# A change to a kernel

A Trainium2 kernel in raw Bass. Each change is traced through the code before it is run; then its result is given, and at the end why.

## The kernel

This version passes the check below. Parts that the changes do not touch are left out, as marked.

~~~python
from contextlib import ExitStack
import concourse.bass as bass
from concourse import mybir
ALU = mybir.AluOpType
ACT = mybir.ActivationFunctionType
F32 = mybir.dt.float32
BF16 = mybir.dt.bfloat16
I32 = mybir.dt.int32
AX_X = mybir.AxisListType.X
P = 128
GROUP = 4
GT = GROUP * P
D = 256
DC = D // P
E = 8
HID = 512
HC = HID // P
H = 8
DK = 128
DV = 64
TAPS = 4
QKV = 2 * H + H * DV // P
VC = H * DV // P
SMALL = E + 2 * H
NEG = -30000.0
LN_EPS = 1e-5
L2_EPS = 1e-6
RMS_EPS = 1e-5
LANES = 4
# ... lines 30 to 35 stand in the diff
    shape[axis] = n
    return ap.to_broadcast(shape)
def col(t, i):
    return t[:, bass.ds(i, 1)]
def build(nc, x, Wq, Wk, Wv, cq, ck, cv, Wb, Wa, A_log, dt_bias, Wg, norm_w, Wo, Wr, W1, b1, W2, b2, out):
    B, T, _ = x.shape
    N = B * T
    NT = N // P
    NG = N // GT
    MT = 2 * NT + E
    xf = x.rearrange("b t d -> (b t) d")
# ... lines 47 to 54 stand in the diff
    with ExitStack() as ctx:
        def sb(name, shape, dt=F32):
            return ctx.enter_context(nc.sbuf_tensor(name, shape, dt))
        keep = {
            "ident": sb("ident", [P, P]), "tri_q": sb("tri_q", [P, CT]), "tri_gt": sb("tri_gt", [P, P]),
            "ones": sb("ones", [P, P]),
            "slot": sb("slot", [P, NT, 2], I32),
            "wtop": sb("wtop", [P, NT, 2]),
            "tile_expert": sb("tile_expert", [1, MT], I32),
            "tile_row": sb("tile_row", [1, MT], I32),
        }
        attention_params = {
            "wqkv": sb("att_wqkv", [P, DC, QKV * P]), "wg": sb("att_wg", [P, DC, H * DV]), "wo": sb("att_wo", [P, VC, D]),
            "cw": sb("att_cw", [P, QKV, TAPS]), "nw": sb("att_nw", [P, 1]),
            "loaded": ctx.enter_context(nc.semaphore("att_params")),
# ... lines 70 to 79 left out
        with ExitStack() as expert_ctx:
            def load(name, shape, source):
                return (expert_ctx.enter_context(nc.sbuf_tensor("moe_" + name, shape, F32)), source,
                        expert_ctx.enter_context(nc.semaphore("moe_loaded_" + name)))
# ... lines 84 to 87 left out
                load("b2b", [P, E, D], b2.rearrange("(o e) n -> o e n", o=1).to_broadcast([P, E, D])),
            )
            norm_and_route(nc, keep, dims, xf, Wr, Wb, Wa, A_log, dt_bias, xn_d, xnT_d, ids_d, stat_d, expert_params)
            experts(nc, keep, dims, expert_params, xn_d, ids_d, yg_d, attention_sources, attention_params["loaded"])
        attention(nc, keep, dims, attention_params, len(attention_sources), xf, xnT_d, yg_d, stat_d, of)
def norm_and_route(nc, keep, dims, xf, Wr, Wb, Wa, A_log, dt_bias, xn_d, xnT_d, ids_d, stat_d, expert_params):
    B, T, N, NT, NG, MT = dims
    ident, tri_q, tri_gt, ones = keep["ident"], keep["tri_q"], keep["tri_gt"], keep["ones"]
    slot, wtop, tile_expert, tile_row = keep["slot"], keep["wtop"], keep["tile_expert"], keep["tile_row"]
    NI = NG // 2
    TI = 2 * GROUP
    CHOOSE, PLACE = 12, 6
    with ExitStack() as ctx:
        def sb(name, shape, dt=F32):
# ... lines 102 to 108 stand in the diff
        tri_lt = sb("tri_lt", [P, P]); tri_le = sb("tri_le", [P, P])
        x_in = sb("x_in", [P, 2, GROUP, D])
        xn = sb("xn", [P, 2, GROUP, D])
        xnT = sb("xnT", [P, 2, DC, GT])
        bnst = sb("bnst", [P, 2, GROUP, 6]); mv = sb("mv", [P, 2, GROUP, 2])
        var_eps = sb("var_eps", [P, 2, GROUP]); rstd = sb("rstd", [P, 2, GROUP])
        std = sb("std", [P, 2, GROUP]); sharp = sb("sharp", [P, GROUP])
        lg = sb("lg", [P, NT, SMALL])
        psT = ctx.enter_context(nc.psum_tensor("route_psT", [P, 2, DC, GT], F32))
        psL = ctx.enter_context(nc.psum_tensor("route_psL", [P, 2, 512], F32))
        psR = ctx.enter_context(nc.psum_tensor("route_psR", [P, 2, 512], F32))
        others, marked, place, picked = (sb(n, [P, TI, E]) for n in ("others", "marked", "place", "picked"))
        first_hot = sb("first_hot", [P, NT, E]); second_hot = sb("second_hot", [P, NT, E])
# ... lines 122 to 150 stand in the diff
            sp.dma_start(w_small[:, :, 0:E], Wr.rearrange("(c p) e -> p c e", p=P)).then_inc(params, 16)
            sp.dma_start(w_small[:, :, E:E + H], Wb.rearrange("(c p) e -> p c e", p=P)).then_inc(params, 16)
            sp.dma_start(w_small[:, :, E + H:SMALL], Wa.rearrange("(c p) e -> p c e", p=P)).then_inc(params, 16)
            sp.dma_start(alog[:, :], A_log.rearrange("(a h) -> a h", a=1).to_broadcast([P, H])).then_inc(params, 16)
            sp.dma_start(dtb[:, :], dt_bias.rearrange("(a h) -> a h", a=1).to_broadcast([P, H])).then_inc(params, 16)
            with sp.Fori(0, NG // 2) as i:
                for par in range(2):
                    g = 2 * i + par
                    sp.wait_ge(xn_made, 4 * g + 4)
                    for l in range(LANES):
# ... lines 161 to 171 stand in the diff
                               pattern=[[1, P]], channel_multiplier=-1).then_inc(consts, 1)
            pool.affine_select(out=tri_lt[:, :], in_=ones[:, :], compare_op=ALU.is_gt, fill=0.0, base=0,
                               pattern=[[1, P]], channel_multiplier=-1).then_inc(consts, 1)
# ... lines 175 to 187 stand in the diff
                if l + 1 < LANES:
                    pool.memset(tri_le[r, CT * l + CT:P], 0.0).then_inc(consts, 1)
                if l:
# ... lines 191 to 199 stand in the diff
                    if not (isinstance(q, int) and q == 0):
# ... lines 201 to 217 stand in the diff
        def _(dve):
            dve.sem_inc(xn_made, 2 * GROUP)
            dve.sem_inc(lg_done, 2)
            dve.sem_inc(xnT_done, 4)
            V = nc.vector
            def normalise(i, par):
                g = 2 * i + par
                dve.wait_ge(x_loaded[par], 16 * LANES * i + 16 * LANES)
                for a in range(GROUP):
                    nc.vector.bn_stats(bnst[:, par, a], x_in[:, par, a]).then_inc(bn_done, 1)
                for a in range(GROUP):
                    dve.wait_ge(bn_done, 4 * g + a + 1)
                    dve.sem_inc(passed, 1)
                    nc.vector.bn_aggr(mv[:, par, a], bnst[:, par, a]).then_inc(aggr_done, 1)
                dve.wait_ge(aggr_done, 4 * g + 4)
                nc.vector.tensor_scalar(var_eps[:, par], mv[:, par, :, 1], LN_EPS, None, ALU.add).then_inc(ve_done, 1)
            def scale(i, par):
# ... lines 235 to 241 left out
                V.tensor_scalar(sharp[:, :], sharp[:, :], -0.5, 1.5, ALU.mult, ALU.add).then_inc(rstd_done, 1)
# ... lines 243 to 255 left out
            def logits(i, par):
                g = 2 * i + par
                dve.wait_ge(lg_mm, g + 1)
                nc.vector.tensor_scalar(lg[:, bass.ds(4 * g, GROUP), :], psL[:, par, 0:GROUP * SMALL].rearrange("p (a s) -> p a s", a=GROUP),
                                        1.0, None, ALU.mult).then_inc(lg_done, 1)
            rw = bc(rank_w[:, :], 1, TI)
            def choose_two(i):
                n = [0]
                def link(ins):
                    n[0] += 1
                    ins.then_inc(choose, 1)
                    dve.wait_ge(choose, CHOOSE * i + n[0])
                dve.wait_ge(lg_done, 2 * i + 4)
                dve.sem_inc(passed, 1)
                logit = lg[:, bass.ds(TI * i, TI), 0:E]
                for hot, top, source in ((first_hot, top1, logit), (second_hot, top2, others[:, :, :])):
                    best = top[:, bass.ds(TI * i, TI)]
                    mine = hot[:, bass.ds(TI * i, TI), :]
                    link(V.tensor_reduce(best, source, op=ALU.max, axis=AX_X))
                    link(V.tensor_tensor(marked[:, :, :], source, bc(best, 2, E), op=ALU.is_equal))
                    link(V.tensor_tensor(marked[:, :, :], marked[:, :, :], rw, op=ALU.mult))
                    link(V.tensor_reduce(pick[:, :], marked[:, :, :], op=ALU.max, axis=AX_X))
                    link(V.tensor_tensor(mine, marked[:, :, :], bc(pick[:, :], 2, E), op=ALU.is_equal))
                    if hot is first_hot:
                        link(V.scalar_tensor_tensor(out=others[:, :, :], in0=mine, scalar=-3.0e38, in1=logit, op0=ALU.mult, op1=ALU.add))
                link(V.tensor_tensor(picked[:, :, :], first_hot[:, bass.ds(TI * i, TI), :], second_hot[:, bass.ds(TI * i, TI), :], op=ALU.add))
                assert n[0] == CHOOSE
            def place_two(i):
                n = [0]
                def link(ins):
                    n[0] += 1
                    ins.then_inc(placed, 1)
                    dve.wait_ge(placed, PLACE * i + n[0])
                dve.wait_ge(ranked, i + 1)
                link(V.tensor_tensor(place[:, :, :], psR[:, 0, 0:TI * E].rearrange("p (t e) -> p t e", e=E), bc(taken[:, :], 1, TI), op=ALU.add))
                link(V.tensor_tensor(taken[:, :], psR[:, 1, 0:E], taken[:, :], op=ALU.add))
                these = bass.ds(TI * i, TI)
# ... lines 293 to 295 left out
                for k, work in enumerate((marked, others)):
                    V.tensor_reduce(spot[:, these, k], work[:, :, :], op=ALU.add, axis=AX_X).then_inc(placed, 1)
                dve.wait_ge(placed, PLACE * i + 6)
                V.tensor_copy(where[:, these, :], spot[:, these, :]).then_inc(located, 1)
                dve.wait_ge(located, i + 1)
                assert n[0] + 4 == PLACE
            normalise(0, 0)
            dve.wait_ge(consts, NCONST)
            V.tensor_copy(taken[:, :], region[:, :]).then_inc(passed, 1)
# ... lines 305 to 315 left out
                logits(i - 1, 1)
                choose_two(i - 1)
                scale(i, 1)
                place_two(i - 1)
            columns(NI - 1, 1)
            logits(NI - 1, 0)
            logits(NI - 1, 1)
            choose_two(NI - 1)
            place_two(NI - 1)
            n = [0]
            def link(ins):
                n[0] += 1
                ins.then_inc(step, 1)
# ... lines 329 to 334 stand in the diff
            link(V.tensor_scalar(tot[:, :], tot[:, :], float(P - 1), None, ALU.add))
            link(V.tensor_copy(e8i[:, :], tot[:, :]))
            link(V.tensor_scalar(e8i[:, :], e8i[:, :], 7, None, ALU.arith_shift_right))
# ... lines 338 to 344 stand in the diff
            link(V.tensor_copy(tile_expert[0:1, :], jsum[0:1, :]))
# ... lines 346 to 351 stand in the diff
            for k, hot in enumerate((first_hot, second_hot)):
                link(V.tensor_tensor(big[k][:, :, :], hot[:, :, :], bc(base[:, :], 1, NT), op=ALU.mult))
                link(V.tensor_reduce(r1[k][:, :], big[k][:, :, :], op=ALU.add, axis=AX_X))
                link(V.tensor_tensor(r1[k][:, :], spot[:, :, k], r1[k][:, :], op=ALU.add))
                link(V.tensor_copy(slot[:, :, k], r1[k][:, :]))
            dve.wait_ge(a_step, 1)
            link(V.tensor_scalar(total[:, :], second[:, :], 1.0, None, ALU.add))
            link(V.reciprocal(weight[:, :], total[:, :]))
            link(V.tensor_copy(wtop[:, :, 0], weight[:, :]))
            link(V.tensor_tensor(wtop[:, :, 1], weight[:, :], second[:, :], op=ALU.mult))
            a_in, u, s, s2, acc, ab, pos = big
            link(V.tensor_tensor(a_in[:, :, :], lg[:, :, E + H:SMALL], bc(dtb[:, :], 1, NT), op=ALU.add))
            link(V.tensor_scalar(ab[:, :, :], a_in[:, :, :], -1.0, None, ALU.mult))
# ... lines 365 to 367 left out
            link(V.tensor_scalar(s[:, :, :], u[:, :, :], 2.0, None, ALU.add))
# ... lines 369 to 371 left out
            link(V.tensor_scalar(acc[:, :, :], s2[:, :, :], 1.0 / 17, 1.0 / 15, ALU.mult, ALU.add))
            for k in (13, 11, 9, 7, 5, 3, 1):
                link(V.tensor_tensor(acc[:, :, :], acc[:, :, :], s2[:, :, :], op=ALU.mult))
                link(V.tensor_scalar(acc[:, :, :], acc[:, :, :], 1.0 / k, None, ALU.add))
            link(V.tensor_tensor(acc[:, :, :], acc[:, :, :], s[:, :, :], op=ALU.mult))
            link(V.tensor_scalar(a_in[:, :, :], a_in[:, :, :], 0.0, None, ALU.max))
            link(V.scalar_tensor_tensor(out=acc[:, :, :], in0=acc[:, :, :], scalar=2.0, in1=a_in[:, :, :], op0=ALU.mult, op1=ALU.add))
            link(V.scalar_tensor_tensor(out=stat[:, :, 1, :], in0=acc[:, :, :], scalar=-1.0, in1=bc(expa[:, :], 1, NT), op0=ALU.mult, op1=ALU.mult))
            g_at = n[0]
            link(V.tensor_scalar(pos[:, :, :], pos[:, :, :], 1.0, None, ALU.add))
# ... lines 382 to 386 left out
        def _(act):
# ... lines 388 to 391 left out
            def store(i, par, more):
                g = 2 * i + par
                act.wait_ge(xn_made, 4 * g + 12)
                act.dma_start(xn_v[g] if isinstance(g, int) else xn_v[bass.ds(g, 1)].rearrange("o p a d -> (o p) a d"), xn[:, par]).then_inc(rows_stored[par], 16)
# ... lines 396 to 401 left out
                act.dma_start(xnT_d[:, :, bass.ds(g * GT, GT)], xnT[:, par]).then_inc(cols_stored[par], 16)
# ... lines 403 to 416 left out
            for k in range(2 + LANES):
                act.wait_ge(mm_step, 1 + k)
                src = (psR[:, 0], psR[:, 1], psL[:, 0], psL[:, 1], psT[:, 0, 0], psT[:, 0, 1])[k]
                nc.scalar.activation(stat[:, :, 2 + k, :], src[:, 0:NT * H].rearrange("p (t h) -> p t h", h=H), ACT.Exp).then_inc(a_step, 1)
            act.wait_ge(step, counts["end"])
            act.wait_ge(a_step, 6 + LANES)
            act.dma_start(stat_d, stat[:, :, :, :]).then_inc(stat_stored, 16)
            act.wait_ge(stat_stored, 16)
# ... lines 425 to 429 left out
        def _(pe):
            pe.sem_inc(tr_done, 2)
            for par in range(2):
                pe.sem_inc(rows_stored[par], 16)
            for par in range(2):
                pe.sem_inc(cols_stored[par], 16)
            pe.wait_ge(params, 80)
            pe.wait_ge(consts, NCONST)
            def columns_logits(i, par):
# ... lines 439 to 441 left out
                for c in range(DC):
                    for a in range(GROUP):
                        last = nc.tensor.transpose(psT[:, par, c, :].rearrange("p (l a t) -> p a l t", l=LANES, a=GROUP)[:, a],
# ... lines 445 to 448 left out
                for a in range(GROUP):
                    for c in range(DC):
                        for l in range(LANES):
# ... lines 452 to 455 left out
            def rank(i):
                pe.wait_ge(choose, CHOOSE * i + CHOOSE)
                mk = picked[:, :, :].rearrange("p t e -> p (t e)")
                nc.tensor.matmul(psR[:, 0, 0:TI * E], tri_lt[:, :], mk, start=True, stop=False)
                for d in range(1, TI):
                    nc.tensor.matmul(psR[:, 0, d * E:TI * E], ones[:, :], mk[:, 0:(TI - d) * E], start=False, stop=(d == TI - 1))
                for t in range(TI):
                    last = nc.tensor.matmul(psR[:, 1, 0:E], ones[:, :], mk[:, t * E:(t + 1) * E], start=(t == 0), stop=(t == TI - 1))
                last.then_inc(ranked, 1)
            columns_logits(0, 0)
            columns_logits(0, 1)
            with pe.Fori(1, NI) as i:
                columns_logits(i, 0)
                rank(i - 1)
                columns_logits(i, 1)
            rank(NI - 1)
            pe.wait_ge(step, counts["g"])
            for dst, tri in ((psR[:, 0], tri_le), (psR[:, 1], tri_gt)):
                nc.tensor.matmul(dst[:, 0:NT * H], tri[:, :], stat[:, :, 1, :], start=True, stop=True).then_inc(mm_step, 1)
            for l, dst in enumerate((psL[:, 0], psL[:, 1], psT[:, 0, 0], psT[:, 0, 1])):
                r = slice(CT * l, CT * l + CT)
                nc.tensor.matmul(dst[:, 0:NT * H], ones[r, :], stat[r, :, 1, :], start=True, stop=True, tile_position=(CT * l, 0)).then_inc(mm_step, 1)
# ... lines 478 to 484 stand in the diff
        def pair(name):
            return [ctx.enter_context(nc.psum_tensor(f"moe_{name}{i}", [P, 512], F32)) for i in range(2)]
# ... lines 487 to 493 stand in the diff
        psX, psHT, psY = pair("psX"), pair("psHT"), pair("psY")
        ids_loaded = [sem(f"ids_loaded{i}") for i in range(2)]
        passed, b1_turned, b1_kept = sem("passed"), sem("b1_turned"), sem("b1_kept")
        x_loaded = [sem(f"tile_loaded{i}") for i in range(2)]
        y_stored = [sem(f"y_stored{i}") for i in range(2)]
        xtr, xT_done, w1_copied, h_mm, hT_done, y_mm, y_done = (
            sem(n) for n in ("xtr", "xT_done", "w1_copied", "h_mm", "hT_done", "y_mm", "y_done"))
        block = ctx.enter_context(nc.Block())
        yg_v = yg_d.rearrange("(t p) d -> t p d", p=P)
        def tile_slots(eng, t):
            where = tile_row[0:1, t:t + 1] if isinstance(t, int) else tile_row[0:1, bass.ds(t, 1)]
            return bass.ds(eng.value_load(where, min_val=0, max_val=last_row), P)
        def before(q, par):
            return (q, 0) if par else (q - 1, 1)
        def after(q, par):
            return (q + 1, 0) if par else (q, 1)
        def steps(eng, step):
            step(None, (0, 0), None)
            step((0, 0), (0, 1), None)
            step((0, 1), (1, 0), (0, 0))
            step((1, 0), (1, 1), (0, 1))
            with eng.Fori(1, MT // 2 - 1) as i:
                for tile in ((i, 1), (i + 1, 0)):
                    step(tile, after(*tile), before(*tile))
            last = (MT // 2 - 1, 1)
            step(last, None, before(*last))
            step(None, None, last)
# ... lines 521 to 527 stand in the diff
                sp.dma_start(tile, source).then_inc(attention_loaded, 16)
            with sp.Fori(1, MT // 2) as q:
                for par in range(2):
                    sp.wait_ge(x_loaded[par], 16 * q)
                    load_ids(q, par)
        @block.gpsimd
        def _(pool):
            def gather(q, par):
                pool.wait_ge(ids_loaded[par], 16 * q + 16)
                pool.wait_ge(xtr, 2 * q + par + 1)
                pool.sem_inc(passed, 1)
                pool.indirect_dma_start(xt[:, par], None, xn_d[:, :], bass.IndirectOffsetOnAxis(ap=ids[:, par, 0:1], axis=0)).then_inc(x_loaded[par], 16)
            def store(q, par):
                t = 2 * q + par
                pool.wait_ge(y_done, t + 3)
                pool.sem_inc(passed, 1)
                pool.dma_start(yg_v[bass.ds(t, 1)].rearrange("o p d -> (o p) d"), y[:, par]).then_inc(y_stored[par], 16)
            for q in range(2):
                for par in range(2):
                    gather(q, par)
            with pool.Fori(2, MT // 2) as q:
                for par in range(2):
                    gather(q, par)
                    store(q - 2, par)
            for q in (MT // 2 - 2, MT // 2 - 1):
                for par in range(2):
                    store(q, par)
            for par in range(2):
                pool.wait_ge(y_stored[par], 8 * MT)
        @block.scalar
        def _(act):
            act.sem_inc(xT_done, 2)
            act.sem_inc(hT_done, 2)
# ... lines 561 to 563 left out
            def step(cur, nxt, prev):
# ... lines 565 to 570 left out
                if cur:
                    q, par = cur
                    t = 2 * q + par
                    e = act.value_load(tile_expert[0:1, t:t + 1] if isinstance(t, int) else tile_expert[0:1, bass.ds(t, 1)], min_val=0, max_val=E - 1)
                    act.wait_ge(h_mm, t + 3)
                    act.wait_ge(y_mm, t + 1)
                    for c in range(HC):
                        last = nc.scalar.activation(hT[:, par, c], psHT[par][:, c * P:(c + 1) * P], ACT.Relu, bias=b1T[:, bass.ds(e * HC + c, 1)])
# ... lines 579 to 581 left out
        def _(dve):
            dve.sem_inc(w1_copied, 2)
            dve.sem_inc(y_done, 2)
            for w in (w1_loaded, b2_loaded):
                dve.wait_ge(w, 16)
            def step(cur, nxt, prev):
                if nxt:
                    q, par = nxt
                    t = 2 * q + par
                    e = dve.value_load(tile_expert[0:1, t:t + 1] if isinstance(t, int) else tile_expert[0:1, bass.ds(t, 1)], min_val=0, max_val=E - 1)
                    dve.wait_ge(h_mm, t + 1)
                    nc.vector.tensor_copy(w1s[:, par], w1[:, bass.ds(e, 1)].rearrange("p o c n -> p (o c) n")).then_inc(w1_copied, 1)
                if prev:
                    q, par = prev
                    t = 2 * q + par
                    e = dve.value_load(tile_expert[0:1, t:t + 1] if isinstance(t, int) else tile_expert[0:1, bass.ds(t, 1)], min_val=0, max_val=E - 1)
# ... lines 598 to 600 left out
                    nc.vector.tensor_tensor(y[:, par], psY[par][:, 0:D], b2b[:, bass.ds(e, 1), :].rearrange("p o n -> p (o n)"), op=ALU.add).then_inc(y_done, 1)
            steps(dve, step)
        @block.tensor
        def _(pe):
            for s in (xtr, h_mm, y_mm):
                pe.sem_inc(s, 2)
# ... lines 607 to 610 left out
            def expert(t):
                return pe.value_load(tile_expert[0:1, t:t + 1] if isinstance(t, int) else tile_expert[0:1, bass.ds(t, 1)], min_val=0, max_val=E - 1)
            def step(cur, nxt, prev):
                if nxt:
                    q, par = nxt
                    t = 2 * q + par
                    pe.wait_ge(x_loaded[par], 16 * q + 16)
                    pe.wait_ge(xT_done, t + 1)
                    for c in range(DC):
                        last = nc.tensor.transpose(psX[par][:, c * P:(c + 1) * P], xt[:, par, c * P:(c + 1) * P], ident[:, :])
# ... lines 621 to 632 left out
                if prev:
# ... lines 634 to 638 left out
                    for c in range(HC):
                        last = nc.tensor.matmul(psY[par][:, 0:D], hT[:, par, c], w2[:, bass.ds(e, 1), c].rearrange("p o n -> p (o n)"),
# ... lines 641 to 644 left out
def attention(nc, keep, dims, loaded_params, NPARAM, xf, xnT_d, yg_d, stat_d, of):
    B, T, N, NT, NG, MT = dims
# ... lines 647 to 654 left out
    DONE = 16 * LANES
    assert U == 32 and CT == 32 and B == LANES and T == NG * LT
    with ExitStack() as ctx:
        def sb(name, shape, dt=F32):
            return ctx.enter_context(nc.sbuf_tensor("att_" + name, shape, dt))
# ... lines 660 to 663 left out
        xt = sb("xt", [P, DC, GT])
        kT = sb("kT", [P, 2, H, GT]); qT = sb("qT", [P, H, GT]); vc = sb("vc", [P, VC, GT]); cv = sb("cv", [P, 2, 2, GT]); sq = sb("sq", [P, 2, GT])
        tails = sb("tails", [P, QKV, LANES, 3]); corr = sb("corr", [P, QKV, LANES, 3]); ctmp = sb("ctmp", [P, QKV, LANES, 3])
        gate = sb("gate", [P, GROUP, HV])
        mst = sb("mst", [P, 2, GROUP, NSTAT, H]); wt = sb("wt", [P, GROUP, 2]); sidx = sb("sidx", [P, GROUP, 2], I32)
# ... lines 669 to 674 left out
        S = sb("S", [P, LANES, HV]); Sd = sb("Sd", [P, LANES, HV])
        passing = sb("passing", [P, 2, HV]); ks, osq = passing[:, 0], passing[:, 1]
        R = sb("R", [P, HV]); W = sb("W", [P, H, LANES, DV])
# ... lines 678 to 696 left out
        consts = ctx.enter_context(nc.semaphore("att_consts"))
# ... lines 698 to 700 left out
        passed = ctx.enter_context(nc.semaphore("att_passed"))
        masks = ctx.enter_context(nc.semaphore("att_masks"))
        NCONST = 11
        def credits(eng, which):
            for n in names[which].split():
                eng.sem_inc(s[n], CREDIT)
# ... lines 707 to 709 left out
        def apart(eng):
            eng.sem_inc(passed, 1)
# ... lines 712 to 723 left out
        def by_lane(ap):
            return ap.rearrange("p (l t) -> p l t", l=LANES)
        def pair_by_lane(ap):
            return ap.rearrange("p h (l t) -> p h l t", l=LANES)
# ... lines 728 to 750 left out
        x_v = xf.rearrange("(l g a t) d -> l g t a d", l=LANES, a=GROUP, t=CT)
        out_v = of.rearrange("(l n t) d -> l n t d", l=LANES, t=CT)
        @block.sync
        def _(sp):
            def load_columns(m):
                wait(sp, "proj_ready", PAIRS * m)
                wait(sp, "gate_ready", GROUP * m)
                sp.dma_start(xt[:, :, :], xnT_d[:, :, bass.ds(m * GT, GT)]).then_inc(xt_loaded, 16)
            def load_stats(m, par):
                wait(sp, "ktok_done", 2 * GROUP * (m - 1))
                wait(sp, "t2_done", GROUP * (m - 1))
                wait(sp, "ks_scaled", GROUP * (m - 1))
                wait(sp, "sd_done", GROUP * (m - 1))
                sp.dma_start(mst[:, par], stat_d[:, bass.ds(m * GROUP, GROUP), :, :]).then_inc(mst_loaded, 16)
            def load_rows(m):
                wait(sp, "fin_done", GROUP * m)
                for q in out_stored:
                    sp.wait_ge(q, 2 * DONE * m + DONE)
                for l in range(LANES):
                    sp.dma_start(xr[lane_rows(l), :, :], x_v[l, bass.ds(m, 1)].rearrange("o t a d -> (o t) a d")).then_inc(xr_loaded, 16)
            def store(m, c):
                wait(sp, "fin_done", GROUP * m + c + 1)
                for l in range(LANES):
                    sp.dma_start(out_v[l, bass.ds(GROUP * m + c, 1)].rearrange("o t d -> (o t) d"), xr[lane_rows(l), c, :]).then_inc(out_stored[c % 2], 16)
# ... lines 775 to 784 left out
            sweep(sp, scan, first)
            for q in out_stored:
                sp.wait_ge(q, 2 * DONE * NG + DONE)
        @block.tensor
        def _(pe):
            credits(pe, "tensor")
            pe.wait_ge(params, 16 * NPARAM)
            pe.wait_ge(consts, NCONST)
            pe.wait_ge(masks, 2)
            MM, TR = nc.tensor.matmul, nc.tensor.transpose
            def project(m, j):
# ... lines 796 to 808 left out
                for h in range(2):
                    for c in range(DC):
                        last = MM(pair_bank(j)[:, h, :], wqkv[:, c, (2 * j + h) * P:(2 * j + h + 1) * P], xt[:, c, :], start=(c == 0), stop=(c == DC - 1))
                last.then_inc(s["proj_ready"], 1)
            def project_gate(m, c):
# ... lines 814 to 819 left out
                for d in range(DC):
                    for l in range(LANES):
                        last = MM(token_bank(c)[lane_rows(l), :], xt[:, d, xt_cols(l, c)], wg[:, d, :], start=(d == 0), stop=(d == DC - 1),
                                  tile_position=(0, CT * l))
                last.then_inc(s["gate_ready"], 1)
            def norms(m, i):
# ... lines 826 to 828 left out
                for h in (2 * i, 2 * i + 1):
                    for l in range(LANES):
                        last = MM(norm_bank[lane_rows(l), :], sel[:, CT - h:2 * CT - h], sq[:, h % 2, :].rearrange("p (c l t) -> p l c t", c=GROUP, l=LANES)[:, l],
# ... lines 832 to 841 left out
            def keys(m, par, cp):
                wait(pe, "silu_done", PAIRS * m + KP)
                for i in range(HU):
                    for l in range(LANES):
# ... lines 846 to 848 left out
            def queries(m, par, cp):
                wait(pe, "silu_done", PAIRS * (m + 1))
                wait(pe, "vr_done", GROUP * (m + 1))
                for i in range(HU):
                    for l in range(LANES):
# ... lines 854 to 873 left out
            def read_keys(m, par, c):
# ... lines 875 to 879 left out
                for h in range(H):
                    for l in range(LANES):
# ... lines 882 to 884 left out
            def read_queries(m, c):
                n = GROUP * m + c
                wait(pe, "oT_done", n - 1)
                for h in range(H):
                    for l in range(LANES):
# ... lines 890 to 892 left out
            def solve(m, c):
# ... lines 894 to 897 left out
                for h in range(H):
                    for l in range(LANES):
# ... lines 900 to 917 left out
            def apply_scores(m, par, c):
# ... lines 919 to 921 left out
                for h in range(H):
                    for l in range(LANES):
# ... lines 924 to 1021 left out
        def _(act):
            credits(act, "scalar")
            for q in out_stored:
                act.sem_inc(q, DONE)
# ... lines 1026 to 1036 left out
            def silu(m, par, j):
# ... lines 1038 to 1045 left out
                for h in range(2):
                    last = A(conv_dst(j, par)[:, h, :].rearrange("p (c l t) -> p l c t", c=GROUP, l=LANES),
                             conv(j)[:, h, :].rearrange("p (l c t) -> p l c t", l=LANES, c=GROUP), ACT.Silu)
# ... lines 1049 to 1159 left out
        def _(dve):
            credits(dve, "vector")
            dve.wait_ge(params, 16 * NPARAM)
            dve.wait_ge(consts, NCONST)
            V = nc.vector
            V.tensor_scalar(negb[:, :, :], bc(tri_q[:, :], 1, HU), -1.0, -NEG, ALU.add, ALU.mult).then_inc(masks, 1)
            V.tensor_scalar(wo[:, :, :], wo[:, :, :], nw[:, 0:1], DV ** 0.5, ALU.mult, ALU.mult).then_inc(masks, 1)
            def taps(m, par, j):
# ... lines 1168 to 1170 left out
                for d in range(1, TAPS):
                    for h in range(2):
# ... lines 1173 to 1175 left out
                        V.scalar_tensor_tensor(out=late, in0=by_lane(src[:, h, :])[:, :, 0:LT - d], scalar=cw[:, 2 * j + h, TAPS - 1 - d:TAPS - d],
                                               in1=late, op0=ALU.mult, op1=ALU.add).then_inc(s["tap"], 1)
# ... lines 1178 to 1181 left out
                V.tensor_tensor(head, head, corr[:, 2 * j:2 * j + 2, :, :], op=ALU.add).then_inc(s["taps_done"], 1)
# ... lines 1183 to 1186 left out
            def query_norms(m):
                wait(dve, "norms_mm", GROUP * (m + 1))
                V.tensor_scalar(nq_rows[:, :, :], norm_bank.rearrange("p (c t) -> p c t", c=GROUP), L2_EPS, RMS_EPS * DK * DV,
                                ALU.add, ALU.mult).then_inc(s["norm_read"], 1)
# ... lines 1191 to 1210 left out
            def invert(m, par, others):
                step = [0]
                def link(ins, alone=False):
                    step[0] += 1
                    ins.then_inc(s["elim"], 1)
                    if not alone:
                        next(others, None)
                    wait(dve, "elim", INVERT * m + step[0])
# ... lines 1219 to 1223 left out
                link(V.tensor_scalar(nk_lane[:, :], diagonal, L2_EPS, None, ALU.add), True)
# ... lines 1225 to 1231 left out
                for j in range(1, 31):
# ... lines 1233 to 1235 left out
                    link(V.tensor_tensor(lanes[:, j + 1:32, 0:j], lanes[:, j + 1:32, 0:j], tmp, op=ALU.add))
# ... lines 1237 to 1253 left out
            def apply_state(m, c, two):
# ... lines 1255 to 1259 left out
                V.tensor_tensor(new, pS[:, :, :].rearrange("p b (h l v) -> p (b h) l v", l=2, v=DV), old,
                                op=ALU.add).then_inc(s["s_done" if two else "s_half"], 1)
            def apply_scores(m, c):
# ... lines 1263 to 1266 left out
                V.tensor_tensor(O[:, :], pC[:, 0, :], t2[:, :], op=ALU.add).then_inc(s["o_sum"], 1)
            def expert_rows(m, c):
# ... lines 1269 to 1273 left out
                V.scalar_tensor_tensor(out=xr[:, c, :], in0=yb[:, c, 0, :], scalar=wt[:, c, 0:1], in1=xr[:, c, :], op0=ALU.mult, op1=ALU.add).then_inc(s["acc1_done"], 1)
            def expert_rows_2(m, c):
                n = GROUP * m + c
                wait(dve, "acc1_done", n + 1)
                V.scalar_tensor_tensor(out=xr[:, c, :], in0=yb[:, c, 1, :], scalar=wt[:, c, 1:2], in1=xr[:, c, :], op0=ALU.mult, op1=ALU.add).then_inc(s["acc2_done"], 1)
            def squares_sum(m, c):
# ... lines 1280 to 1282 left out
                V.tensor_reduce(ss[:, :], heads(osq), op=ALU.add, axis=AX_X).then_inc(s["ss_done"], 1)
# ... lines 1284 to 1291 left out
            def out(m, c):
# ... lines 1293 to 1295 left out
                V.tensor_tensor(xr[:, c, :], pE[:, 0:D], xr[:, c, :], op=ALU.add).then_inc(s["fin_done"], 1)
# ... lines 1297 to 1361 left out
        def _(pool):
# ... lines 1363 to 1375 left out
            G.affine_select(out=identb[:, :], in_=identb[:, :], compare_op=ALU.not_equal, fill=1.0, base=0,
                            pattern=[[-1, P]], channel_multiplier=1).then_inc(consts, 1)
            G.wait_ge(consts, NCONST)
            G.wait_ge(params, 16 * NPARAM)
            def tap_weight(d, w):
                return bc(cw[:, :, d:d + 1], 2, LANES).to_broadcast([P, QKV, LANES, w])
            def halo(m, name, a, b, done):
# ... lines 1383 to 1386 left out
                for d in (1, 2):
# ... lines 1388 to 1390 left out
                    last = G.tensor_tensor(corr[:, a:b, :, 0:w], corr[:, a:b, :, 0:w], ctmp[:, a:b, :, 0:w], op=ALU.add)
# ... lines 1392 to 1399 left out
            def gather(m):
                wait(G, "acc2_done", GROUP * m)
                apart(G)
                G.tensor_copy(wt[:, :, :], keep["wtop"][:, bass.ds(GROUP * m, GROUP), :]).then_inc(s["wt_done"], 1)
                G.tensor_copy(sidx[:, :, :], keep["slot"][:, bass.ds(GROUP * m, GROUP), :]).then_inc(s["sidx_done"], 1)
                wait(G, "sidx_done", m + 1)
                apart(G)
                for c in range(GROUP):
                    for k in range(2):
                        G.indirect_dma_start(yb[:, c, k, :], None, yg_d[:, :], bass.IndirectOffsetOnAxis(ap=sidx[:, c, k:k + 1], axis=0)).then_inc(y_loaded, 16)
# ... lines 1410 to 1418 left out
            def read(m, par, c):
# ... lines 1420 to 1422 left out
                G.tensor_tensor(Sd[:, :, :].rearrange("p l (h v) -> p l h v", h=H), S[:, :, :].rearrange("p l (h v) -> p l h v", h=H),
                                bc(mst[:, par, c, 4:4 + LANES, :], 3, DV), op=ALU.mult).then_inc(s["sd_done"], 1)
# ... lines 1425 to 1429 left out
            def factor(m, c):
# ... lines 1431 to 1433 left out
                G.tensor_tensor(f1[:, :], ss[:, :], nq[:, c, 0:H], op=ALU.add).then_inc(s["f_step"], 1)
# ... lines 1435 to 1468 left out
def kernel(**inputs):
# ... lines 1470 to 1475 left out
    for name in _INS:
        a = _np.ascontiguousarray(inputs[name])
        arrays[f"in_{name}_dram"] = a
        args.append(nc.dram_tensor(f"in_{name}_dram", a.shape, _mybir.dt.from_np(a.dtype), kind="ExternalInput").ap())
    out = nc.dram_tensor("out_dram", inputs["L0_attn_x"].shape, _mybir.dt.float32, kind="ExternalOutput").ap()
# ... lines 1481 to 1483 left out
~~~

## The check

Each version is built for the chip and then run in the instruction-level simulator with its race detector on. The run must end, and the outputs must be finite and agree with the reference within bounds. A version can fail by a data race, a semaphore race, a deadlock, NaN or inf, wrong values, a read of memory that it has not written, or a refusal by the build. The simulator fills memory that was never written with NaN and refuses most reads of bytes that still belong to an earlier tile.

## Change 1, to the kernel above

~~~diff
--- before.py
+++ after.py
@@ -30,6 +30,7 @@
 CT = P // LANES
 LT = GROUP * CT
 NSTAT = 4 + LANES
+WIDE = 128
 def bc(ap, axis, n):
     ap = ap.unsqueeze(axis)
     shape = list(ap.shape)
@@ -47,8 +48,8 @@
     of = out.rearrange("b t d -> (b t) d")
     xn_d = nc.dram_tensor("xn_rows", [N, D], F32, kind="Internal").ap()
     xnT_d = nc.dram_tensor("xn_cols", [P, DC, N], F32, kind="Internal").ap()
-    slots = E * N + E * P
-    ids_d = nc.dram_tensor("slot_tokens", [slots, 1], I32, kind="Internal").ap()
+    slots = E * (N + P)
+    ids_d = nc.dram_tensor("slot_tokens", [slots, WIDE], I32, kind="Internal").ap()
     yg_d = nc.dram_tensor("expert_out", [MT * P, D], F32, kind="Internal").ap()
     stat_d = nc.dram_tensor("token_stats", [P, NT, NSTAT, H], F32, kind="Internal").ap()
     dims = (B, T, N, NT, NG, MT)
@@ -102,7 +103,6 @@
             return ctx.enter_context(nc.sbuf_tensor("route_" + name, shape, dt))
         def sem(name):
             return ctx.enter_context(nc.semaphore("route_" + name))
-        zero = sb("zero", [P, (E * N + E * P) // P], I32)
         stat = sb("stat", [P, NT, NSTAT, H])
         w_small = sb("w_small", [P, DC, SMALL])
         alog = sb("alog", [P, H]); dtb = sb("dtb", [P, H]); expa = sb("expa", [P, H])
@@ -122,29 +122,30 @@
         pick = sb("pick", [P, TI]); spot = sb("spot", [P, NT, 2]); where = sb("where", [P, NT, 2], I32)
         top1 = sb("top1", [P, NT]); top2 = sb("top2", [P, NT])
         taken = sb("taken", [P, E]); region = sb("region", [P, E]); region_i = sb("region_i", [P, E], I32)
-        token = sb("token", [P, NT], I32); tok = sb("tok", [P, 2, TI], I32); idx = sb("idx", [P, 2, TI, 2], I32)
+        token = sb("token", [P, NT], I32); tok = sb("tok", [P, 2, TI, WIDE], I32); idx = sb("idx", [P, 2, TI, 2], I32)
         big = [sb(f"route{i}", [P, NT, E]) for i in range(7)]
         r1 = [sb(f"row{i}", [P, NT]) for i in range(4)]
         e8 = [sb(f"per_expert{i}", [P, E]) for i in range(6)]
         e8i = sb("per_expert_int", [P, E], I32)
         rank_w = sb("rank_w", [P, E])
         jt = sb("jt", [1, MT]); jcmp = sb("jcmp", [1, MT, E]); jsum = sb("jsum", [1, MT])
+        part = sb("part", [P, 1]); beyond = sb("beyond", [P, E]); rest = sb("rest", [P, E], I32); blank = sb("blank", [P, WIDE], I32)
         jrow = sb("jrow", [1, MT, E]); room = sb("room", [P, E])
         consts, params, xn_made = sem("consts"), sem("params"), sem("xn_made")
         x_loaded = [sem(f"x_loaded{par}") for par in range(2)]
         bn_done, aggr_done, ve_done, std_done, rstd_done = (sem(n) for n in ("bn_done", "aggr_done", "ve_done", "std_done", "rstd_done"))
         choose, placed, ranked, idx_copied = (sem(n) for n in ("choose", "placed", "ranked", "idx_copied"))
-        located = sem("located")
+        located, rest_known, rest_stored = sem("located"), sem("rest_known"), sem("rest_stored")
         scattered = [sem(f"scattered{par}") for par in range(2)]
         tr_done, xnT_done, lg_mm, lg_done = sem("tr_done"), sem("xnT_done"), sem("lg_mm"), sem("lg_done")
         rows_stored = [sem(f"rows_stored{par}") for par in range(2)]
         cols_stored = [sem(f"cols_stored{par}") for par in range(2)]
-        zeroed, passed, stat_stored = sem("zeroed"), sem("passed"), sem("stat_stored")
+        passed, stat_stored = sem("passed"), sem("stat_stored")
         step, a_step, mm_step, p_step = sem("route_step"), sem("route_exp"), sem("route_mm"), sem("route_iota")
         block = ctx.enter_context(nc.Block())
         x_v = xf.rearrange("(l g a t) d -> l g t a d", l=LANES, a=GROUP, t=CT)
         xn_v = xn_d.rearrange("(g a p) d -> g p a d", a=GROUP, p=P)
-        NCONST = 14 + 2 * (LANES - 1) + LANES
+        NCONST = 15 + 2 * (LANES - 1) + LANES
         counts = {}
         @block.sync
         def _(sp):
@@ -161,11 +162,12 @@
                         sp.dma_start(x_in[CT * l:CT * l + CT, par], x_v[l, bass.ds(g, 1)].rearrange("o t a d -> (o t) a d")).then_inc(x_loaded[par], 16)
         @block.gpsimd
         def _(pool):
-            pool.memset(zero[:, :], 0).then_inc(consts, 1)
+            pool.memset(tok[:, :, :, :], 0).then_inc(consts, 1)
+            pool.memset(blank[:, :], 0).then_inc(consts, 1)
             pool.memset(ident[:, :], 0.0).then_inc(consts, 1)
             pool.memset(ones[:, :], 1.0).then_inc(consts, 1)
             pool.iota(token[:, :], pattern=[[P, NT]], base=0, channel_multiplier=1).then_inc(consts, 1)
-            pool.wait_ge(consts, 4)
+            pool.wait_ge(consts, 5)
             pool.affine_select(out=ident[:, :], in_=ident[:, :], compare_op=ALU.not_equal, fill=1.0, base=0,
                                pattern=[[-1, P]], channel_multiplier=1).then_inc(consts, 1)
             pool.affine_select(out=tri_le[:, :], in_=ones[:, :], compare_op=ALU.is_ge, fill=0.0, base=0,
@@ -175,13 +177,13 @@
             pool.affine_select(out=tri_gt[:, :], in_=ones[:, :], compare_op=ALU.is_gt, fill=0.0, base=0,
                                pattern=[[-1, P]], channel_multiplier=1).then_inc(consts, 1)
             pool.iota(e8i[:, :], pattern=[[-1, E]], base=E, channel_multiplier=0).then_inc(consts, 1)
-            pool.wait_ge(consts, 9)
+            pool.wait_ge(consts, 10)
             pool.tensor_copy(rank_w[:, :], e8i[:, :]).then_inc(consts, 1)
             pool.iota(jcmp[0:1, :, 0].bitcast(I32), pattern=[[1, MT]], base=0, channel_multiplier=0).then_inc(consts, 1)
-            pool.iota(region_i[:, :], pattern=[[N, E]], base=0, channel_multiplier=0).then_inc(consts, 1)
-            pool.wait_ge(consts, 12)
+            pool.iota(region_i[:, :], pattern=[[N + P, E]], base=0, channel_multiplier=0).then_inc(consts, 1)
+            pool.wait_ge(consts, 13)
             pool.tensor_copy(region[:, :], region_i[:, :]).then_inc(consts, 1)
-            pool.wait_ge(consts, 13)
+            pool.wait_ge(consts, 14)
             pool.tensor_copy(jt[0:1, :], jcmp[0:1, :, 0].bitcast(I32)).then_inc(consts, 1)
             for l in range(LANES):
                 r = slice(CT * l, CT * l + CT)
@@ -191,9 +193,7 @@
                     pool.memset(tri_gt[r, 0:CT * l], 0.0).then_inc(consts, 1)
                 pool.tensor_copy(tri_q[r, :], tri_le[r, r]).then_inc(consts, 1)
             pool.wait_ge(consts, NCONST)
-            pool.dma_start(ids_d.rearrange("(p r) a -> p (r a)", p=P), zero[:, :]).then_inc(zeroed, 16)
             pool.sem_inc(idx_copied, 1)
-            pool.wait_ge(zeroed, 16)
             def scatter(q):
                 for par in range(2):
                     i = 2 * q + par
@@ -201,17 +201,22 @@
                         pool.wait_ge(scattered[par], 2 * TI * 16 * q)
                     pool.wait_ge(located, i + 1)
                     pool.sem_inc(passed, 1)
-                    pool.tensor_copy(tok[:, par], token[:, bass.ds(TI * i, TI)]).then_inc(idx_copied, 1)
+                    pool.tensor_copy(tok[:, par, :, 0], token[:, bass.ds(TI * i, TI)]).then_inc(idx_copied, 1)
                     pool.tensor_copy(idx[:, par], where[:, bass.ds(TI * i, TI), :]).then_inc(idx_copied, 1)
                     pool.wait_ge(idx_copied, 2 * i + 3)
                     pool.sem_inc(passed, 1)
                     for a in range(TI):
                         for k in range(2):
                             pool.indirect_dma_start(ids_d[:, :], bass.IndirectOffsetOnAxis(ap=idx[:, par, a, k:k + 1], axis=0),
-                                                    tok[:, par, a:a + 1], None).then_inc(scattered[par], 16)
+                                                    tok[:, par, a], None).then_inc(scattered[par], 16)
             scatter(0)
             with pool.Fori(1, NI // 2) as q:
                 scatter(q)
+            pool.wait_ge(rest_known, 1)
+            pool.sem_inc(passed, 1)
+            for e in range(E):
+                pool.indirect_dma_start(ids_d[:, :], bass.IndirectOffsetOnAxis(ap=rest[:, e:e + 1], axis=0), blank[:, :], None).then_inc(rest_stored, 16)
+            pool.wait_ge(rest_stored, 16 * E)
             for par in range(2):
                 pool.wait_ge(scattered[par], 2 * TI * 16 * (NI // 2))
         @block.vector
@@ -329,6 +334,9 @@
                 dve.wait_ge(step, n[0])
             weight, total, second, gap = r1
             tot, tiles_f, end, base, zer8, tmp8 = e8
+            link(V.tensor_copy(part[:, :], token[:, 0:1]))
+            link(V.tensor_scalar(beyond[:, :], taken[:, :], part[:, 0:1], None, ALU.add))
+            V.tensor_copy(rest[:, :], beyond[:, :]).then_inc(rest_known, 1)
             link(V.tensor_tensor(gap[:, :], top2[:, :], top1[:, :], op=ALU.subtract))
             gap_at = n[0]
             link(V.tensor_tensor(tot[:, :], taken[:, :], region[:, :], op=ALU.subtract))
@@ -338,7 +346,7 @@
             link(V.tensor_copy(tiles_f[:, :], e8i[:, :]))
             link(V.memset(zer8[:, :], 0.0))
             link(V.tensor_tensor_scan(out=end[:, :], data0=tiles_f[:, :], data1=zer8[:, :], initial=0.0, op0=ALU.add, op1=ALU.add))
-            link(V.tensor_scalar(room[:, :], tiles_f[:, :], -float(P), float(N), ALU.mult, ALU.add))
+            link(V.tensor_scalar(room[:, :], tiles_f[:, :], -float(P), float(N + P), ALU.mult, ALU.add))
             link(V.tensor_tensor(jcmp[0:1, :, :], bc(jt[0:1, :], 2, E), bc(end[0:1, :], 1, MT), op=ALU.is_ge))
             link(V.tensor_reduce(jsum[0:1, :], jcmp[0:1, :, :], op=ALU.add, axis=AX_X))
             link(V.tensor_scalar(jsum[0:1, :], jsum[0:1, :], float(E - 1), None, ALU.min))
@@ -346,6 +354,8 @@
             link(V.tensor_tensor(jrow[0:1, :, :], jcmp[0:1, :, :], bc(room[0:1, :], 1, MT), op=ALU.mult))
             link(V.tensor_reduce(jsum[0:1, :], jrow[0:1, :, 0:E - 1], op=ALU.add, axis=AX_X))
             link(V.scalar_tensor_tensor(out=jsum[0:1, :], in0=jt[0:1, :], scalar=float(P), in1=jsum[0:1, :], op0=ALU.mult, op1=ALU.add))
+            link(V.tensor_scalar(jcmp[0:1, :, 0], jcmp[0:1, :, E - 1], -1.0, 1.0, ALU.mult, ALU.add))
+            link(V.tensor_tensor(jsum[0:1, :], jsum[0:1, :], jcmp[0:1, :, 0], op=ALU.mult))
             link(V.tensor_copy(tile_row[0:1, :], jsum[0:1, :]))
             link(V.tensor_tensor(base[:, :], end[:, :], tiles_f[:, :], op=ALU.subtract))
             link(V.scalar_tensor_tensor(out=base[:, :], in0=base[:, :], scalar=float(P), in1=region[:, :], op0=ALU.mult, op1=ALU.subtract))
@@ -478,7 +488,7 @@
 def experts(nc, keep, dims, expert_params, xn_d, ids_d, yg_d, attention_sources, attention_loaded):
     B, T, N, NT, NG, MT = dims
     ident, tile_expert, tile_row = keep["ident"], keep["tile_expert"], keep["tile_row"]
-    last_row = E * N + (E - 1) * P
+    last_row = E * (N + P) - P
     with ExitStack() as ctx:
         def sb(name, shape, dt=F32):
             return ctx.enter_context(nc.sbuf_tensor("moe_" + name, shape, dt))
@@ -487,7 +497,7 @@
         def sem(name):
             return ctx.enter_context(nc.semaphore("moe_" + name))
         (w1, _, w1_loaded), (w2, _, w2_loaded), (b1r, _, b1_loaded), (b2b, _, b2_loaded) = expert_params
-        ids = sb("ids", [P, 2, 1], I32)
+        ids = sb("ids", [P, 2, 16], I32)
         xt = sb("xt", [P, 2, D]); xT = sb("xT", [P, 2, DC, P])
         b1T = sb("b1T", [P, E * HC])
         w1s = sb("w1s", [P, 2, DC, HID]); hT = sb("hT", [P, 2, HC, P]); y = sb("y", [P, 2, D])
@@ -521,7 +531,7 @@
         @block.sync
         def _(sp):
             def load_ids(q, par):
-                sp.dma_start(ids[:, par], ids_d[tile_slots(sp, 2 * q + par), :]).then_inc(ids_loaded[par], 16)
+                sp.dma_start(ids[:, par], ids_d[tile_slots(sp, 2 * q + par), 0:16]).then_inc(ids_loaded[par], 16)
             for par in range(2):
                 load_ids(0, par)
             for tile, source in attention_sources:
~~~

### Trace

1. Hunks in order.
- `WIDE = 128` is added.
- `slots = E * (N + P)` is the same total as before. `ids_d` becomes `[slots, WIDE]`.
- `zero` is removed.
- `tok` becomes `[P, 2, TI, WIDE]`. `part`, `beyond`, `rest` and `blank` are new.
- `zeroed` is removed. `rest_known` and `rest_stored` are new. `NCONST` goes from 14 to 15 plus the lane terms.
- Pool prologue: `tok` and `blank` memsets replace the `zero` memset, the waits rise by one, and the region stride becomes `N + P`.
- The zero-fill DMA and its wait go.
- Scatter: it copies into column 0 and sends rows of 128 ints. After the loop come eight blank scatters.
- Vector: `part`, `beyond`, `rest`; `room` with `N + P`; two links that mask `jsum`.
- Experts: `last_row`, `ids` `[P, 2, 16]`, and a load of columns 0:16.

2. `consts` count. tok 1, blank 2, ident 3, ones 4, token 5, then wait 5. Four affine_selects reach 9 and the `e8i` iota 10, then wait 10. `rank_w` is 11, the jcmp iota 12, `region_i` 13, then wait 13 before `region` reads `region_i`. `region` is 14, then wait 14, and `jt` is 15. Lanes add 3 + 3 + 4, so the total is `15 + 2 * (LANES - 1) + LANES` = 25. Every waited value is the whole count issued so far, so no partial set of increments meets it. Any `consts` wait in the left-out scalar lines is unseen.

3. Removed block: `zeroed` had one DMA and one wait, and both go. No printed line still names `zero` or `zeroed`. What must be replaced is the initialisation of `ids_d`, examined next.

4. Which rows of `ids_d` are written? `region[e] = e(N+P)`. Tokens of expert e fill rows region .. taken-1, where `taken` starts as `region` and gains `psR[:, 1, 0:E]`, a ones-matmul total that is equal on all partitions. `beyond = taken + part`, and `part` is `token[:, 0:1]`, which from the iota with base 0 and multiplier 1 is the partition number p. So blanks fill taken .. taken+127. With c tokens the written span is region .. region+c+127. The largest c is N, giving offset N+127, the last row of the stride N+P. There is no overflow into the next expert, and for e = 7 the last row is slots-1.

5. Which rows are read? A used tile of expert e starts at offset 128k with k < ceil(c/128), so its last row offset is at most c+126. That lies inside the written span. Check `tile_row`: j*128 plus the sum over finished experts of (N+P - 128*tiles) gives e(N+P) + 128(j - tiles before e). For expert 0, j = 0 gives 0. For expert 1 with tiles_0 = 3 and j = 3: 384 + N+P - 384 = N+P, equal to `region[1]`. This agrees.

6. Unused tiles, j >= end[7]: would they read unwritten rows? `jcmp[.., E-1]` is 1 there, so `-1*1+1` = 0 and `jsum` becomes 0. Tile row 0 covers rows 0..127. Expert 0 wrote 0..c+127 for any c, even c = 0, so all are written. For used tiles the mask is 1 and the row is kept. The mask is written to `jcmp[:, :, 0]` after `jrow` and `tile_expert` have consumed jcmp. Each is a `link` with its own wait, so nothing needs the old column.

7. Columns. Is every one of the 128 columns defined? `tok` is memset whole before `wait_ge(consts, NCONST)`. The copy touches only `[:, par, :, 0]`, TI elements against TI from `token`. `tok[:, par, a]` is `[P, 128]`, matching an `ids_d` row, and `blank` is `[P, 128]` of zeros. The expert load takes `0:16` into `ids[:, par]`, `[P, 16]` on both sides. The gather uses `ids[:, par, 0:1]`, which is column 0: the token id, or 0 for a blank. Token 0 is a valid row of `xn_d`.

8. Bounds: `last_row = E*(N+P) - P`, plus 128 rows, ends exactly at slots. The true maximum, in expert 7 with c = N, is 7(N+P)+N-P, which is lower.

9. Race on `ids_d` between blank scatters and token scatters still in flight? The Trainium skill's DMA page states that DMAs through one engine are not ordered, so row disjointness has to carry this. Tokens use rows below taken[e] and blanks rows from taken[e] up to region[e+1]-1. No row is shared. Within one blank DMA the 128 indices are distinct, and across e the spans lie in separate regions. The token scatters were already mutually unordered over disjoint rows. `blank` is only read after its memset.

10. `rest` hand-off. `part` is linked and waited. `beyond` reads `part` after that wait and is itself waited. The `rest` copy increments `rest_known`. Pool waits `rest_known` 1 before its descriptors read `rest`, and nothing rewrites it. `taken` is final because `place_two(NI - 1)` waits each link on `placed`. Vector's read of `token` follows its `wait_ge(consts, NCONST)`, and Pool never rewrites `token`. `part[:, 0:1]` is an fp32 `[P, 1]` scalar in SBUF, which is legal. The values are integers below 2^24, so the casts are exact.

11. `rest_stored`: eight DMAs of 16, waited at `16 * E` = 128, the full sum, so no intermediate fill can pass. Both `scattered` waits remain: each scatter call adds 2*TI*16 = 256 per parity, and the Fori wait `256*q` covers the reuse of `tok` and `idx`. For q = 1 that is 256, all of q = 0's DMAs of that parity. Deadlock? Vector reaches `rest` after the last `place_two`, which depends on PE and not on Pool's tail. Pool waits one way only.

12. Step counts: `gap_at`, `g_at` and `counts` come from `n[0]`, so the two early links and two later ones shift them together. The unlinked `rest` copy does not touch `step`. `base` is `(end - tiles)*128 - region`, and slot = spot + base drops the new region stride again, so `yg_d` indices stay packed below MT*128.

13. Space. `NT * H` fits a 512-column bank, so NT is at most 64. Route growth is 8192 - 64 for tok, 512 for blank and about 68 for the small tiles, less up to 2080 for zero: about 6.6 KB. Around it at NT = 64 stand w1 32 KB, w2 32 KB, b2b 8 KB, attention weights about 29 KB, and route tiles about 80 KB with stat 16 KB, xn/x_in/xnT 24 KB and big 14 KB. With `keep` the sum is roughly 190 KiB, clear of the roughly 208 usable. One semaphore more, net, is small against the 256 on the core, of which some are reserved.

14. Weighing: nothing found fails. The riskiest new access is the expert phase's read of `ids_d` rows that no fill initialises any more. It is closed by the blank scatter at `taken + part` together with the mask that sends unused tiles to row 0, and by `pool.wait_ge(rest_stored, 16 * E)`. The remaining doubt is whether the race detector sees the data-dependent rows exactly. The forecast is a pass.

Verdict before the run: it passes the check (chance of passing: 87 in 100).

### Result

The version passed the check. It also gave the right result on a Trainium2 chip.

## Why change 1 passed

A near version read memory that it had not written, or went out of bounds:

~~~text
RuntimeError: Attempt to read data for DRAM tensor slot_tokens accessed memory that's partially uninitialized
~~~

From that version to this one (the hunks that bear on the fault; 6 others are left out):

~~~diff
--- before.py
+++ after.py
@@ -130,4 +130,5 @@
         rank_w = sb("rank_w", [P, E])
         jt = sb("jt", [1, MT]); jcmp = sb("jcmp", [1, MT, E]); jsum = sb("jsum", [1, MT])
+        part = sb("part", [P, 1]); beyond = sb("beyond", [P, E]); rest = sb("rest", [P, E], I32); blank = sb("blank", [P, WIDE], I32)
         jrow = sb("jrow", [1, MT, E]); room = sb("room", [P, E])
         consts, params, xn_made = sem("consts"), sem("params"), sem("xn_made")
@@ -163,8 +164,9 @@
         def _(pool):
             pool.memset(tok[:, :, :, :], 0).then_inc(consts, 1)
+            pool.memset(blank[:, :], 0).then_inc(consts, 1)
             pool.memset(ident[:, :], 0.0).then_inc(consts, 1)
             pool.memset(ones[:, :], 1.0).then_inc(consts, 1)
             pool.iota(token[:, :], pattern=[[P, NT]], base=0, channel_multiplier=1).then_inc(consts, 1)
-            pool.wait_ge(consts, 4)
+            pool.wait_ge(consts, 5)
             pool.affine_select(out=ident[:, :], in_=ident[:, :], compare_op=ALU.not_equal, fill=1.0, base=0,
                                pattern=[[-1, P]], channel_multiplier=1).then_inc(consts, 1)
@@ -176,11 +178,11 @@
                                pattern=[[-1, P]], channel_multiplier=1).then_inc(consts, 1)
             pool.iota(e8i[:, :], pattern=[[-1, E]], base=E, channel_multiplier=0).then_inc(consts, 1)
-            pool.wait_ge(consts, 9)
+            pool.wait_ge(consts, 10)
             pool.tensor_copy(rank_w[:, :], e8i[:, :]).then_inc(consts, 1)
             pool.iota(jcmp[0:1, :, 0].bitcast(I32), pattern=[[1, MT]], base=0, channel_multiplier=0).then_inc(consts, 1)
-            pool.iota(region_i[:, :], pattern=[[N, E]], base=0, channel_multiplier=0).then_inc(consts, 1)
-            pool.wait_ge(consts, 12)
+            pool.iota(region_i[:, :], pattern=[[N + P, E]], base=0, channel_multiplier=0).then_inc(consts, 1)
+            pool.wait_ge(consts, 13)
             pool.tensor_copy(region[:, :], region_i[:, :]).then_inc(consts, 1)
-            pool.wait_ge(consts, 13)
+            pool.wait_ge(consts, 14)
             pool.tensor_copy(jt[0:1, :], jcmp[0:1, :, 0].bitcast(I32)).then_inc(consts, 1)
             for l in range(LANES):
@@ -211,4 +213,9 @@
             with pool.Fori(1, NI // 2) as q:
                 scatter(q)
+            pool.wait_ge(rest_known, 1)
+            pool.sem_inc(passed, 1)
+            for e in range(E):
+                pool.indirect_dma_start(ids_d[:, :], bass.IndirectOffsetOnAxis(ap=rest[:, e:e + 1], axis=0), blank[:, :], None).then_inc(rest_stored, 16)
+            pool.wait_ge(rest_stored, 16 * E)
             for par in range(2):
                 pool.wait_ge(scattered[par], 2 * TI * 16 * (NI // 2))
@@ -328,4 +335,7 @@
             weight, total, second, gap = r1
             tot, tiles_f, end, base, zer8, tmp8 = e8
+            link(V.tensor_copy(part[:, :], token[:, 0:1]))
+            link(V.tensor_scalar(beyond[:, :], taken[:, :], part[:, 0:1], None, ALU.add))
+            V.tensor_copy(rest[:, :], beyond[:, :]).then_inc(rest_known, 1)
             link(V.tensor_tensor(gap[:, :], top2[:, :], top1[:, :], op=ALU.subtract))
             gap_at = n[0]
@@ -337,5 +347,5 @@
             link(V.memset(zer8[:, :], 0.0))
             link(V.tensor_tensor_scan(out=end[:, :], data0=tiles_f[:, :], data1=zer8[:, :], initial=0.0, op0=ALU.add, op1=ALU.add))
-            link(V.tensor_scalar(room[:, :], tiles_f[:, :], -float(P), float(N), ALU.mult, ALU.add))
+            link(V.tensor_scalar(room[:, :], tiles_f[:, :], -float(P), float(N + P), ALU.mult, ALU.add))
             link(V.tensor_tensor(jcmp[0:1, :, :], bc(jt[0:1, :], 2, E), bc(end[0:1, :], 1, MT), op=ALU.is_ge))
             link(V.tensor_reduce(jsum[0:1, :], jcmp[0:1, :, :], op=ALU.add, axis=AX_X))
@@ -345,4 +355,6 @@
             link(V.tensor_reduce(jsum[0:1, :], jrow[0:1, :, 0:E - 1], op=ALU.add, axis=AX_X))
             link(V.scalar_tensor_tensor(out=jsum[0:1, :], in0=jt[0:1, :], scalar=float(P), in1=jsum[0:1, :], op0=ALU.mult, op1=ALU.add))
+            link(V.tensor_scalar(jcmp[0:1, :, 0], jcmp[0:1, :, E - 1], -1.0, 1.0, ALU.mult, ALU.add))
+            link(V.tensor_tensor(jsum[0:1, :], jsum[0:1, :], jcmp[0:1, :, 0], op=ALU.mult))
             link(V.tensor_copy(tile_row[0:1, :], jsum[0:1, :]))
             link(V.tensor_tensor(base[:, :], end[:, :], tiles_f[:, :], op=ALU.subtract))
@@ -536,8 +547,5 @@
                 pool.wait_ge(xtr, 2 * q + par + 1)
                 pool.sem_inc(passed, 1)
-                pool.tensor_scalar(valid[:, par], ids[:, par, 0:1], 0, N - 1, ALU.max, ALU.min).then_inc(masked, 1)
-                pool.wait_ge(masked, 2 * q + par + 1)
-                pool.sem_inc(passed, 1)
-                pool.indirect_dma_start(xt[:, par], None, xn_d[:, :], bass.IndirectOffsetOnAxis(ap=valid[:, par, 0:1], axis=0)).then_inc(x_loaded[par], 16)
+                pool.indirect_dma_start(xt[:, par], None, xn_d[:, :], bass.IndirectOffsetOnAxis(ap=ids[:, par, 0:1], axis=0)).then_inc(x_loaded[par], 16)
             def store(q, par):
                 t = 2 * q + par
~~~

The change removes the zero fill of `ids_d`, so every row the expert phase loads must now be written by a scatter. The easiest break is in the rows past an expert's last token and in the tiles no expert uses.

Both are covered. `beyond` is `taken` plus the partition number, so the eight blank scatters write rows `taken` to `taken + 127` of each expert. A used tile ends at offset c + 126 at most for c tokens. The stride `N + P` in `region_i`, matched by `float(N + P)` in `room`, keeps those 128 rows inside the expert's own region even when c = N. Unused tiles have `jcmp[0:1, :, E - 1]` equal to 1, so the mask sends them to row 0, and rows 0 to 127 are always written. `pool.wait_ge(rest_stored, 16 * E)` waits for the full 128 before the block ends.

The near version had no `blank` scatters and no mask, and its regions were N apart. It clamped ids with `valid`, but only after they had been loaded. Its message names `slot_tokens` as partially uninitialized; the reader is likely the `load_ids` DMA. `tok` was already cleared whole there, so the missing rows are the cause. The rule that such a read fails comes from the check and the message.

The trace in hindsight. The forecast was right. Steps 4 to 6 decided it: written span, used tiles, unused tiles. Step 9 has two false phrases. "blanks rows from taken[e] up to region[e+1]-1": they reach only `taken[e]` + 127, which is that row only when c = N, as step 4 had it. "The token scatters were already mutually unordered": within one parity, scatter q first waits for `2 * TI * 16 * q`, so those rounds are ordered. Disjoint rows still close the race. Step 12 on `spot` and step 13 on the `w1` and `w2` sizes rested on left-out lines. The result settles the doubts about space and about how the detector treats data-dependent rows for this input.

To carry over. When a bulk fill of an indexed DRAM table is replaced by targeted writes, compare the rows written with the rows read for a full region, an empty one, a partly filled last tile and an unused tile; a clamp on the loaded values does not cover the load itself.
